# A change to a kernel

A Trainium2 kernel in raw Bass. Each change is traced through the code before it is run; then its result is given, and at the end why.

## The inputs

From the reference program:

~~~python
kernel_name = 'mk_adaln_ffn_d1_seqx_r4_50c2d7'
_drawn_inputs = setup_inputs
def setup_inputs(seed: int=0):
    np.random.seed(seed)
    _w = jnp.asarray
    def _rec_inputs():
        import jax
        import jax.numpy as jnp
        _rk = jax.random.key(seed)
        x = -1.394e-06 + 0.9999 * jax.random.normal(jax.random.fold_in(_rk, 1), (16, 256, 512), jnp.float32)
        _lenS = 256 - jax.random.randint(jax.random.fold_in(_rk, 7), (16,), 0, max(1, 256 // 4) + 1, jnp.int32)
        _lenS2 = 256 - jax.random.randint(jax.random.fold_in(_rk, 8), (16,), 0, max(1, 256 // 4) + 1, jnp.int32)
        cond_2048 = -0.00499425 + 1.0058 * jax.random.normal(jax.random.fold_in(_rk, 11), (16, 512), jnp.float32)
        return (x, cond_2048)
    x, cond_2048 = _rec_inputs()
    def _L0_cond_setup():
        import jax, jax.numpy as jnp
        import numpy as np
        B, T, D = (16, 128, 512)
        key = jax.random.key(seed)
        k0, k1, k2, k3 = jax.random.split(key, 4)
        scale = 1.0 / np.sqrt(D)
        return {'initial_state': jax.random.normal(k0, (B, D), jnp.float32), 'inputs': jax.random.normal(k1, (B, T, D), jnp.float32), 'W_ih': jax.random.normal(k2, (D, 3 * D), jnp.float32) * scale, 'W_hh': jax.random.normal(k3, (D, 3 * D), jnp.float32) * scale, 'b_ih': jnp.zeros((3 * D,), jnp.float32), 'b_hh': jnp.zeros((3 * D,), jnp.float32)}
    _L0_cond_all = _L0_cond_setup()
    _L0_cond_in = {k: v for k, v in _L0_cond_all.items() if k in ('W_ih', 'W_hh', 'b_ih', 'b_hh')}
    del _L0_cond_all
    def _L0_ffn_setup():
        import jax, jax.numpy as jnp
        import numpy as np
        NUM_EXPERTS = 16
        C = 1.0
        key = jax.random.key(seed)
        k1, k2, k3 = jax.random.split(key, 3)
        b, s, h = (4, 512, 512)
        return {'x': jax.random.normal(k1, (b, s, h), dtype=jnp.float32), 'router_w': jax.random.normal(k2, (h, NUM_EXPERTS), dtype=jnp.float32) * 0.02, 'router_b': jnp.zeros((NUM_EXPERTS,), dtype=jnp.float32), 'expert_w': jax.random.normal(k3, (h, h), dtype=jnp.float32) * 0.02, 'expert_b': jnp.zeros((h,), dtype=jnp.float32)}
    _L0_ffn_all = _L0_ffn_setup()
    _L0_ffn_in = {k: v for k, v in _L0_ffn_all.items() if k in ('router_w', 'router_b', 'expert_w', 'expert_b')}
    del _L0_ffn_all
    return {'x': x, 'cond_2048': cond_2048, 'L0_cond_W_ih': _L0_cond_in['W_ih'], 'L0_cond_W_hh': _L0_cond_in['W_hh'], 'L0_cond_b_ih': _L0_cond_in['b_ih'], 'L0_cond_b_hh': _L0_cond_in['b_hh'], 'L0_ffn_router_w': _L0_ffn_in['router_w'], 'L0_ffn_router_b': _L0_ffn_in['router_b'], 'L0_ffn_expert_w': _L0_ffn_in['expert_w'], 'L0_ffn_expert_b': _L0_ffn_in['expert_b']}
def setup_inputs(seed=0):
    import zlib
    import numpy as np
    out = dict(_drawn_inputs(seed))
    spreads = {'L0_cond_b_ih': (0.0, 0.8),
     'L0_cond_b_hh': (0.0, 0.8),
     'L0_ffn_router_b': (0.0, 0.8),
     'L0_ffn_expert_b': (0.0, 0.718)}
    factors = {'cond_2048': 8.0, 'L0_cond_W_hh': 4.561, 'L0_ffn_router_w': 3.627}
    for name, (base, spread) in spreads.items():
        noise = np.random.default_rng([zlib.crc32(name.encode()), seed]).standard_normal(out[name].shape)
        drawn = base * np.exp(spread * noise) if base else spread * noise
        out[name] = jnp.asarray(drawn.astype(out[name].dtype))
    for name, factor in factors.items():
        out[name] = (out[name] * factor).astype(out[name].dtype)
    return out
~~~

## The kernel

This version passes the check below.

~~~python
import concourse.bass as bass
from concourse import mybir
from contextlib import ExitStack
def gru_expert_choice_kernel(nc, x, cond, w_ih, w_hh, b_ih, b_hh, router_w, router_b, expert_w, expert_b, out):
    F32, I32 = mybir.dt.float32, mybir.dt.int32
    ALU = mybir.AluOpType
    ACT = mybir.ActivationFunctionType
    AX = mybir.AxisListType
    B, T, D = x.shape
    NE = router_w.shape[1]
    P = 128
    Q = 32
    J = P // Q
    K = D // P
    G = 3
    TT = P // B
    NT = T // TT
    BODY = 2 * TT
    TURNS = T // BODY
    CAP = (B * T) // NE
    NG = 4
    NI = NT // NG
    TOP_BIT = 29
    ROUNDS = (TOP_BIT + 1) // 2
    XS = 24
    PH = 8
    HALF = (slice(0, K // 2), slice(K // 2, K))
    x_tiles = x.rearrange("b (i t) d -> i t b d", t=TT)
    x_phases = x.rearrange("b (h i t) d -> h t b i d", t=TT, i=PH)
    out_tiles = out.rearrange("b (i t) d -> i t b d", t=TT)
    ctx = ExitStack()
    with ctx:
        def sb(name, shape, dt=F32):
            return ctx.enter_context(nc.sbuf_tensor(name, shape, dt))
        def pb(name, shape):
            return ctx.enter_context(nc.psum_tensor(name, shape, F32))
        def sem(name):
            return ctx.enter_context(nc.semaphore(name))
        whh = sb("whh", [P, K, G * D])
        wih = sb("wih", [P, K, G * D])
        we = sb("we", [P, K, D])
        WIN = P - NE
        wr_wide = sb("wr_wide", [P, K, WIN + P])
        wr_window = sb("wr_window", [P, K, P])
        be = sb("be", [P, D])
        br = sb("br", [P, 1])
        b_rows = sb("b_rows", [P, 2, Q])
        b_cols = sb("b_cols", [P, 2, Q])
        gate_bias = sb("gate_bias", [P, G, K])
        hn_bias = sb("hn_bias", [P, K, B])
        zeros = sb("zeros", [P, B])
        ident = sb("ident", [P, P])
        x_in = sb("x_in", [P, 2, D])
        xT = sb("xT", [P, K, P])
        giT = sb("giT", [P, 2, G, K, P])
        h0 = sb("h0", [P, P])
        hist = sb("hist", [P, 2, K, P])
        raw = sb("raw", [P, G, P])
        pre_rz = sb("pre_rz", [P, 2, K, B])
        th_rz = sb("th_rz", [P, 2, K, B, 2])
        hn_pair = sb("hn_pair", [P, K, B, 2])
        pre_n = sb("pre_n", [P, K, B, 2])
        n_t = sb("n_t", [P, K, B, 2])
        z_pair = sb("z_pair", [P, K, B, 2])
        half_h = sb("half_h", [P, K, B])
        state = sb("state", [P, 2, K, B, 2])
        ffn = sb("ffn", [P, NT, D])
        xs = sb("xs", [P, XS, D])
        free = [wih[:, c // 3, (c % 3) * D:(c % 3 + 1) * D] for c in range(3 * K)]
        S, chosen, above, tie, prefix, rank, zeros_w = (free[c] for c in range(7))
        junk = free[9:12]
        logits_T = free[8]
        scores = logits_T.rearrange("p (n e) -> p n e", e=NE)
        same_expert = sb("same_expert", [P, P])
        before = sb("before", [P, P])
        group_of = sb("group_of", [P, NI])
        row = sb("row", [P, NT])
        row_inv = sb("row_inv", [P, NT])
        thr = sb("thr", [P, 1], I32)
        cand = sb("cand", [P, 3], I32)
        steps = sb("steps", [P, 2, 3], I32)
        kept = sb("kept", [P, 1], I32)
        cnt = sb("cnt", [P, 3])
        reached = sb("reached", [P, 3])
        n_reached = sb("n_reached", [P, 1])
        need = sb("need", [P, 1])
        R = sb("R", [P, B])
        others = sb("others", [P, B])
        scan_b = sb("scan_b", [P, B])
        offset = sb("offset", [P, B])
        weight = sb("weight", [P, NG, NI])
        gh_ps = pb("gh_ps", [P, G, P])
        xT_ps = pb("xT_ps", [P, K, P])
        gi_ps = [pb(f"gi_ps{g}", [P, K, P]) for g in range(G)]
        ffn_ps = pb("ffn_ps", [P, D])
        log_ps = pb("log_ps", [P, NG, P])
        cnt_ps = pb("cnt_ps", [P, 4 * B])
        w_early = sem("w_early")
        w_late = sem("w_late")
        start_zeroed = sem("start_zeroed")
        h0_loaded = sem("h0_loaded")
        h0_turned = sem("h0_turned")
        ident_cleared = sem("ident_cleared")
        masks_step = sem("masks_step")
        masks_ready = sem("masks_ready")
        b_turned = sem("b_turned")
        bias_ready = sem("bias_ready")
        x_loaded = [sem(f"x_loaded{p}") for p in range(2)]
        xT_done = sem("xT_done")
        xT_ready = sem("xT_ready")
        gi_done = [sem(f"gi_done{g}") for g in range(G)]
        giT_ready = [sem(f"giT_ready{g}") for g in range(G)]
        gh_done = sem("gh_done")
        h_ready = [sem(f"h_ready{a}") for a in range(2)]
        raw_rz = [sem(f"raw_rz{a}") for a in range(2)]
        raw_n = [sem(f"raw_n{a}") for a in range(2)]
        pre_rz_ready = [sem(f"pre_rz_ready{a}") for a in range(2)]
        th_rz_ready = [sem(f"th_rz_ready{a}") for a in range(2)]
        hn_pair_ready = [sem(f"hn_pair_ready{a}") for a in range(2)]
        pre_n_ready = [sem(f"pre_n_ready{a}") for a in range(2)]
        n_ready = [sem(f"n_ready{a}") for a in range(2)]
        z_pair_ready = [sem(f"z_pair_ready{a}") for a in range(2)]
        half_h_ready = sem("half_h_ready")
        hist_ready = sem("hist_ready")
        ffn_done = sem("ffn_done")
        ffn_stored = sem("ffn_stored")
        br_ready = sem("br_ready")
        window_ready = sem("window_ready")
        log_done = sem("log_done")
        soft = sem("soft")
        soft_exp = sem("soft_exp")
        shifted = sem("shifted")
        cand_ready = sem("cand_ready")
        cnt_own = sem("cnt_own")
        cnt_all = sem("cnt_all")
        kept_ready = sem("kept_ready")
        reached_ready = sem("reached_ready")
        R_ready = sem("R_ready")
        R_summed = sem("R_summed")
        chosen_ready = sem("chosen_ready")
        weight_done = sem("weight_done")
        weight_ready = sem("weight_ready")
        xs_loaded = [sem(f"xs_loaded{p}") for p in range(NT // PH)]
        out_ready = sem("out_ready")
        stored = sem("stored")
        block = ctx.enter_context(nc.Block())
        @block.sync
        def _(sp):
            def load_x(n, parity):
                sp.dma_start(x_in[:, parity, :], x_tiles[n]).then_inc(x_loaded[parity], 16)
            load_x(0, 0)
            load_x(1, 1)
            sp.wait_ge(start_zeroed, 1)
            for kc in range(K):
                sp.dma_start(wih[:, kc, :], w_ih[kc * P:(kc + 1) * P, :]).then_inc(w_early, 16)
            for k in range(K):
                sp.dma_start(we[:, k, :], expert_w[k * P:(k + 1) * P, :]).then_inc(w_late, 16)
                sp.dma_start(wr_wide[:, k, WIN:WIN + NE], router_w[k * P:(k + 1) * P, :]).then_inc(w_late, 16)
            sp.dma_start(be[:, :], expert_b.partition_broadcast(P)).then_inc(w_late, 16)
            for i in range(NI):
                sp.dma_start(br[i * NE:(i + 1) * NE, :], router_b.rearrange("(e o) -> e o", o=1)).then_inc(w_late, 16)
            with sp.Fori(0, NT // 2 - 1) as m:
                for parity in range(2):
                    sp.wait_ge(xT_done, m * 2 + parity + 1)
                    load_x(m * 2 + parity + 2, parity)
            for ph in range(NT // PH):
                first_slot = ph * PH % XS
                if ph * PH >= XS:
                    sp.wait_ge(out_ready, ph * PH - XS + PH)
                for tt in range(TT):
                    sp.dma_start(xs[tt * B:(tt + 1) * B, first_slot:first_slot + PH, :],
                                 x_phases[ph, tt]).then_inc(xs_loaded[ph], 16)
            with sp.Fori(0, NT // 2) as m:
                sp.wait_ge(out_ready, m * 2 + 1)
                sp.dma_start(out_tiles[m * 2], ffn[:, m * 2, :]).then_inc(stored, 16)
            sp.wait_ge(stored, NT * 16)
        @block.gpsimd
        def _(pool):
            step = 0
            def select(out_, pattern, op, fill_, base, mult):
                nonlocal step
                if step:
                    pool.wait_ge(masks_step, step)
                step += 1
                nc.gpsimd.affine_select(out=out_, in_=out_, pattern=pattern, compare_op=op, fill=fill_,
                                        base=base, channel_multiplier=mult).then_inc(masks_step, 1)
            nc.gpsimd.memset(ident[:, :], 0.0).then_inc(ident_cleared, 1)
            nc.gpsimd.memset(same_expert[:, :], 0.0).then_inc(ident_cleared, 1)
            nc.gpsimd.memset(group_of[:, :], 1.0).then_inc(ident_cleared, 1)
            pool.wait_ge(ident_cleared, 3)
            select(ident[:, :], [[-1, P]], ALU.not_equal, 1.0, 0, 1)
            for i in range(NI):
                select(same_expert[:, :], [[0, NI], [-1, NE]], ALU.not_equal, 1.0, -NE * i, 1)
            select(group_of[:, :], [[-NE, NI]], ALU.is_ge, 0.0, 0, 1)
            select(group_of[:, :], [[NE, NI]], ALU.is_ge, 0.0, NE - 1, -1)
            pool.wait_ge(masks_step, step)
            nc.gpsimd.tensor_copy(before[:, :], same_expert[:, :]).then_inc(masks_step, 1)
            step += 1
            select(before[:, :], [[1, P]], ALU.is_gt, 0.0, 0, -1)
            pool.wait_ge(masks_step, step)
            nc.gpsimd.memset(zeros[:, :], 0.0).then_inc(masks_ready, 1)
        @block.scalar
        def _(act):
            act.wait_ge(start_zeroed, 1)
            for j in range(J):
                for n, b in enumerate((b_ih, b_hh)):
                    act.dma_start(b_rows[Q * j:Q * j + G * K, n, :],
                                  b.rearrange("(r j c) -> j r c", j=J, c=Q)[j]).then_inc(w_early, 16)
            for k in range(K):
                act.dma_start(whh[:, k, :], w_hh[k * P:(k + 1) * P, :]).then_inc(w_late, 16)
            for j in range(J):
                act.dma_start(h0[Q * j:Q * j + B, :],
                              cond.rearrange("b (k j c) -> j b k c", j=J, c=Q)[j]).then_inc(h0_loaded, 16)
            def evacuate_xT(n):
                act.wait_ge(xT_done, n + 1)
                nc.scalar.activation(xT[:, :, :], xT_ps[:, :, :], ACT.Copy).then_inc(xT_ready, 1)
            def evacuate_gi(n, parity, g):
                act.wait_ge(gi_done[g], n + 1)
                for k in range(K):
                    last = nc.scalar.activation(giT[:, parity, g, k, :], gi_ps[g][:, k, :], ACT.Identity,
                                                bias=gate_bias[:, g, k:k + 1])
                last.then_inc(giT_ready[g], 1)
            def tanh_rz(t, a):
                act.wait_ge(pre_rz_ready[a], t + 1)
                nc.scalar.activation(th_rz[:, :, HALF[a], :, 1], pre_rz[:, :, HALF[a], :], ACT.Tanh,
                                     scale=0.5).then_inc(th_rz_ready[a], 1)
            def tanh_n(t, a):
                act.wait_ge(pre_n_ready[a], t + 1)
                nc.scalar.activation(n_t[:, HALF[a], :, 1], pre_n[:, HALF[a], :, 1], ACT.Tanh).then_inc(n_ready[a], 1)
            def keep_state(t, s):
                act.wait_ge(h_ready[1], t + 2)
                nc.scalar.activation(hist[:, s // TT % 2, :, s % TT * B:(s % TT + 1) * B], state[:, s % 2, :, :, 1],
                                     ACT.Copy).then_inc(hist_ready, 1)
            def move_window(m, first):
                if not first:
                    act.wait_ge(log_done, m * 2)
                offset = WIN if first else WIN - m // 2 * NE
                nc.scalar.activation(wr_window[:, :, :], wr_wide[:, :, bass.ds(offset, P)],
                                     ACT.Copy).then_inc(window_ready, 1)
            def turn(m, first, last):
                for par in range(2):
                    i = m * 2 + par
                    for s in range(TT):
                        t = m * BODY + (par * TT + s)
                        has_next = not (last and par == 1)
                        if not (first and par == 0 and s == 0):
                            keep_state(m * BODY + (par * TT + s - 1), (par * TT + s - 1) % BODY)
                        if s == 0 and not (first and par == 0):
                            evacuate_gi(i, par, 2)
                        if s == 1 and has_next:
                            evacuate_xT(i + 1)
                        if s == 3 and par == 0:
                            if first:
                                act.wait_ge(w_late, (3 * J + 1 + NI) * 16)
                            move_window(m, first)
                        if s == 5 and has_next:
                            evacuate_gi(i + 1, 1 - par, 0)
                        if s == 7 and has_next:
                            evacuate_gi(i + 1, 1 - par, 1)
                        tanh_rz(t, 0)
                        tanh_n(t, 0)
                        tanh_rz(t, 1)
                        tanh_n(t, 1)
            evacuate_xT(0)
            act.wait_ge(bias_ready, 1)
            for g in range(G):
                evacuate_gi(0, 0, g)
            turn(0, True, False)
            with act.Fori(1, TURNS - 1) as m:
                turn(m, False, False)
            turn(TURNS - 1, False, True)
            keep_state(T - 1, BODY - 1)
            act.wait_ge(shifted, 1)
            nc.scalar.activation(scores, scores, ACT.Exp).then_inc(soft_exp, 1)
            with act.Fori(0, NT // 2) as m:
                act.wait_ge(out_ready, m * 2 + 2)
                act.dma_start(out_tiles[m * 2 + 1], ffn[:, m * 2 + 1, :]).then_inc(stored, 16)
        @block.tensor
        def _(pe):
            def transpose_x(n, parity, loads):
                pe.wait_ge(x_loaded[parity], loads)
                for kc in range(K):
                    mm = nc.tensor.transpose(xT_ps[:, kc, :], x_in[:, parity, kc * P:(kc + 1) * P], ident[:, :])
                mm.then_inc(xT_done, 1)
            def project(n, g, k, kc, prior):
                if g == 0 and k == 0 and kc == 0:
                    pe.wait_ge(xT_ready, n + 1)
                if k == 0 and kc == 0 and prior:
                    pe.wait_ge(giT_ready[g], n)
                first = g * D + k * P
                mm = nc.tensor.matmul(gi_ps[g][:, k, :], wih[:, kc, first:first + P], xT[:, kc, :], start=(kc == 0), stop=(kc == K - 1),
                                      skip_group_check=True)
                if k == K - 1 and kc == K - 1:
                    mm.then_inc(gi_done[g], 1)
            def expert(n, par, k, prior):
                if k == 0:
                    pe.wait_ge(hist_ready, n * TT + TT)
                    if prior:
                        pe.wait_ge(ffn_stored, n)
                mm = nc.tensor.matmul(ffn_ps[:, :], hist[:, par, k, :], we[:, k, :], start=(k == 0), stop=(k == K - 1))
                if k == K - 1:
                    mm.then_inc(ffn_done, 1)
            def router(n, par):
                pe.wait_ge(hist_ready, n * TT + TT)
                if par == 0:
                    pe.wait_ge(window_ready, n // 2 + 1)
                for k in range(K):
                    mm = nc.tensor.matmul(log_ps[:, n % NG, :], wr_window[:, k, :], hist[:, par, k, :],
                                          start=False, stop=(k == K - 1), skip_group_check=True)
                mm.then_inc(log_done, 1)
            def start_logits():
                nc.tensor.matmul(log_ps[:, :, :], ident[:, :], br[:, :].broadcast_to([P, NG * P]),
                                 start=True, stop=False, skip_group_check=True)
            def recurrent(t, par, s):
                for k in range(K):
                    if k % (K // 2) == 0:
                        pe.wait_ge(h_ready[k // (K // 2)], t + 1)
                    for j in range(J):
                        mm = nc.tensor.matmul(
                            gh_ps[Q * j:Q * j + B, :, :].rearrange("b g (k c) -> b (g k) c", c=Q),
                            state[:, 1 - s % 2, k, :, 1],
                            whh[:, k, :].rearrange("p (r j c) -> p j r c", j=J, c=Q)[:, j],
                            start=(k == 0), stop=(k == K - 1))
                mm.then_inc(gh_done, 1)
            GI = [(g, k, kc) for g in range(G) for k in range(K) for kc in range(K)]
            GI_STEPS = [0, 4, 4, 4, 9, 9, 9, 9]
            def turn(m, first, last):
                for par in range(2):
                    i = m * 2 + par
                    has_next = not (last and par == 1)
                    has_prior = not (first and par == 0)
                    at = 0
                    for s in range(TT):
                        recurrent(m * BODY + (par * TT + s), par, s)
                        if s == 0 and has_next:
                            transpose_x(i + 1, 1 - par, (m + par) * 16 + 16)
                        if s < K and has_prior:
                            expert(i - 1, 1 - par, s, not (first and par == 1))
                        if s == 0 and has_prior:
                            router(i - 1, 1 - par)
                        if has_next:
                            for g, k, kc in GI[at:at + GI_STEPS[s]]:
                                project(i + 1, g, k, kc, True)
                            at += GI_STEPS[s]
            pe.wait_ge(masks_ready, 1)
            transpose_x(0, 0, 16)
            pe.wait_ge(w_early, (K + 2 * J) * 16)
            for g, k, kc in GI:
                project(0, g, k, kc, False)
            pe.wait_ge(w_late, (3 * J + 1 + NI) * 16)
            start_logits()
            turn(0, True, False)
            with pe.Fori(1, TURNS - 1) as m:
                turn(m, False, False)
            turn(TURNS - 1, False, True)
            router(NT - 1, 1)
            for k in range(K):
                expert(NT - 1, 1, k, True)
            def sum_counts(r):
                pe.wait_ge(cnt_own, r + 1)
                nc.tensor.matmul(cnt_ps[:, 0:3], same_expert[:, :], cnt[:, :], start=True, stop=True).then_inc(cnt_all, 1)
            sum_counts(0)
            with pe.Fori(0, ROUNDS // 2) as r:
                sum_counts(r * 2 + 1)
                sum_counts(r * 2 + 2)
            sum_counts(ROUNDS)
            pe.wait_ge(R_ready, 1)
            nc.tensor.matmul(gi_ps[0][:, 0, 0:B], same_expert[:, :], R[:, :], start=True, stop=True)
            nc.tensor.matmul(gi_ps[1][:, 0, 0:B], before[:, :], R[:, :], start=True, stop=True).then_inc(R_summed, 1)
            pe.wait_ge(chosen_ready, 1)
            for g in range(NG):
                mm = nc.tensor.matmul(gi_ps[2][:, 0, g * NI:(g + 1) * NI],
                                      chosen[:, g * P:(g + 1) * P],
                                      group_of[:, :], start=True, stop=True, skip_group_check=True)
            mm.then_inc(weight_done, 1)
        @block.vector
        def _(dve):
            V = nc.vector
            V.memset(th_rz[:, :, :, :, :], 0.0)
            V.memset(n_t[:, :, :, :], 0.0)
            V.memset(b_rows[:, :, :], 0.0)
            V.memset(wr_wide[:, :, :], 0.0)
            V.memset(h0[:, :], 0.0).then_inc(start_zeroed, 1)
            V.memset(gh_ps[:, :, :], 0.0)
            dve.wait_ge(w_early, (K + 2 * J) * 16)
            V.transpose(b_cols[:, :, :], b_rows[:, :, :]).then_inc(b_turned, 1)
            dve.wait_ge(b_turned, 1)
            bi, bh = (b_cols[:, n, 0:G * K].rearrange("p (g k) -> p g k", g=G) for n in range(2))
            V.tensor_tensor(gate_bias[:, 0:2, :], bi[:, 0:2, :], bh[:, 0:2, :], ALU.add)
            V.scalar_tensor_tensor(gate_bias[:, 2, :], bh[:, 2, :], 0.5, bi[:, 2, :], ALU.mult, ALU.add)\
                .then_inc(bias_ready, 1)
            dve.wait_ge(masks_ready, 1)
            for k in range(K):
                V.tensor_scalar(hn_bias[:, k, :], zeros[:, :], bh[:, 2, k:k + 1], 0.5, ALU.add, ALU.mult)
            dve.wait_ge(h0_loaded, J * 16)
            V.transpose(raw[:, 0, :], h0[:, :]).then_inc(h0_turned, 1)
            dve.wait_ge(h0_turned, 1)
            first_state = raw[:, 0, :].rearrange("p (k q) -> p k q", q=Q)[:, :, 0:B]
            V.tensor_scalar(half_h[:, :, :], first_state, 0.5, None, ALU.mult).then_inc(half_h_ready, 1)
            for a in range(2):
                V.tensor_copy(state[:, 1, HALF[a], :, 1], first_state[:, HALF[a]]).then_inc(h_ready[a], 1)
            dve.wait_ge(w_late, (3 * J + 1 + NI) * 16)
            raw_k = raw[:, :, :].rearrange("p g (k q) -> p g k q", q=Q)
            def step(t, par, s):
                cols = slice(s * B, (s + 1) * B)
                def turned(gates, half, done=None):
                    ins = V.transpose(raw[:, gates, half], gh_ps[:, gates, half])
                    if done is not None:
                        ins.then_inc(done, 1)
                def add_gi_rz(a):
                    dve.wait_ge(raw_rz[a], t + 1)
                    V.tensor_tensor(pre_rz[:, :, HALF[a], :], raw_k[:, 0:2, HALF[a], 0:B], giT[:, par, 0:2, HALF[a], cols],
                                    ALU.add).then_inc(pre_rz_ready[a], 1)
                def half_hn(a):
                    V.scalar_tensor_tensor(hn_pair[:, HALF[a], :, 0], raw_k[:, 2, HALF[a], 0:B], 0.5,
                                           hn_bias[:, HALF[a], :], ALU.mult, ALU.add)
                def half_hn_and_gi(a):
                    V.scalar_tensor_tensor(hn_pair[:, HALF[a], :, 1], raw_k[:, 2, HALF[a], 0:B], 0.5,
                                           giT[:, par, 2, HALF[a], cols], ALU.mult, ALU.add).then_inc(hn_pair_ready[a], 1)
                def pairs(buf, a):
                    return buf[:, HALF[a]].rearrange("p k b two -> p (k b two)")
                def sum_n(a):
                    V.tensor_tensor_scan(pairs(pre_n, a), pairs(th_rz[:, 0], a), pairs(hn_pair, a), 0.0,
                                         ALU.mult, ALU.add).then_inc(pre_n_ready[a], 1)
                def z_parts(a):
                    V.tensor_scalar(z_pair[:, HALF[a], :, 0], th_rz[:, 1, HALF[a], :, 1], -0.5, 0.5, ALU.mult, ALU.add)
                    V.scalar_tensor_tensor(z_pair[:, HALF[a], :, 1], th_rz[:, 1, HALF[a], :, 1], 1.0,
                                           half_h[:, HALF[a], :], ALU.add, ALU.mult).then_inc(z_pair_ready[a], 1)
                def new_state(a):
                    dve.wait_ge(n_ready[a], t + 1)
                    V.tensor_tensor_scan(pairs(state[:, s % 2], a), pairs(n_t, a), pairs(z_pair, a), 0.0,
                                         ALU.mult, ALU.add).then_inc(h_ready[a], 1)
                half = (slice(0, P // 2), slice(P // 2, P))
                dve.wait_ge(gh_done, t + 1)
                turned(slice(0, 2), half[0], raw_rz[0])
                turned(slice(2, 3), half[0], raw_n[0])
                add_gi_rz(0)
                dve.wait_ge(raw_n[0], t + 1)
                half_hn(0)
                half_hn_and_gi(0)
                turned(slice(0, 1), half[1])
                dve.wait_ge(hn_pair_ready[0], t + 1)
                turned(slice(2, 3), half[1])
                dve.wait_ge(th_rz_ready[0], t + 1)
                sum_n(0)
                z_parts(0)
                turned(slice(1, 2), half[1], raw_rz[1])
                dve.wait_ge(z_pair_ready[0], t + 1)
                half_hn(1)
                new_state(0)
                add_gi_rz(1)
                half_hn_and_gi(1)
                dve.wait_ge(hn_pair_ready[1], t + 1)
                dve.wait_ge(th_rz_ready[1], t + 1)
                sum_n(1)
                z_parts(1)
                dve.wait_ge(z_pair_ready[1], t + 1)
                new_state(1)
                dve.wait_ge(h_ready[1], t + 2)
                V.tensor_scalar(half_h[:, :, :], state[:, s % 2, :, :, 1], 0.5, None, ALU.mult).then_inc(half_h_ready, 1)
            def store_ffn(n, c):
                half = slice(c * D // 2, (c + 1) * D // 2)
                if c == 0:
                    dve.wait_ge(ffn_done, n + 1)
                ins = V.tensor_tensor(ffn[:, n, half], ffn_ps[:, half], be[:, half], ALU.add)
                if c == 1:
                    ins.then_inc(ffn_stored, 1)
            def turn(m, first, last):
                for par in range(2):
                    i = m * 2 + par
                    for g in range(G):
                        dve.wait_ge(giT_ready[g], i + 1)
                    for s in range(TT):
                        step(m * BODY + (par * TT + s), par, s)
                        if not (first and par == 0):
                            if s in (4, 5):
                                store_ffn(i - 1, s - 4)
            turn(0, True, False)
            with dve.Fori(1, TURNS - 1) as m:
                turn(m, False, False)
            turn(TURNS - 1, False, True)
            chain = 0
            def link(ins):
                nonlocal chain
                chain += 1
                ins.then_inc(soft, 1)
                dve.wait_ge(soft, chain)
            dve.wait_ge(log_done, NT)
            link(V.transpose(logits_T, log_ps[:, :, :]))
            link(V.tensor_reduce(row[:, :], scores, AX.X, ALU.max))
            V.tensor_tensor(scores, scores, row[:, :].unsqueeze(2).broadcast_to([P, NT, NE]), ALU.subtract)\
                .then_inc(shifted, 1)
            V.memset(zeros_w, 0.0)
            V.memset(thr[:, :], 0)
            for c in range(3):
                V.memset(cand[:, c:c + 1], (c + 1) << TOP_BIT - 1)
                V.memset(steps[:, 0, c:c + 1], (c + 1) << TOP_BIT - 1)
            dve.wait_ge(soft_exp, 1)
            link(V.tensor_reduce(row[:, :], scores, AX.X, ALU.add))
            link(V.reciprocal(row_inv[:, :], row[:, :]))
            link(V.tensor_tensor(scores, scores, row_inv[:, :].unsqueeze(2).broadcast_to([P, NT, NE]), ALU.mult))
            link(V.transpose(S, logits_T))
            def refine(r, new, old, first=False):
                if not first:
                    dve.wait_ge(cnt_all, r)
                    V.tensor_scalar(reached[:, :], cnt_ps[:, 0:3], float(CAP), None, ALU.is_ge, ALU.add,
                                    accum_out=n_reached[:, :]).then_inc(reached_ready, 1)
                    dve.wait_ge(reached_ready, r)
                    V.tensor_tensor(kept[:, :], n_reached[:, :], steps[:, old, 0:1], ALU.mult).then_inc(kept_ready, 1)
                    dve.wait_ge(kept_ready, r)
                    V.scalar_tensor_tensor(cand[:, :], steps[:, new, :], kept[:, :], thr[:, :].broadcast_to([P, 3]),
                                           ALU.bitwise_or, ALU.bitwise_or).then_inc(cand_ready, 1)
                    dve.wait_ge(cand_ready, r)
                for c in range(3):
                    last = V.tensor_scalar(junk[c], S, cand[:, c:c + 1].bitcast(F32), None, ALU.is_ge, ALU.add,
                                           accum_out=cnt[:, c:c + 1])
                last.then_inc(cnt_own, 1)
                if not first:
                    V.tensor_tensor(thr[:, :], thr[:, :], kept[:, :], ALU.bitwise_or)
                V.tensor_scalar(steps[:, 1 - new, :], steps[:, new, :], 2, None, ALU.logical_shift_right)
            refine(0, 0, 1, True)
            store_ffn(NT - 1, 0)
            store_ffn(NT - 1, 1)
            with dve.Fori(0, ROUNDS // 2) as r:
                refine(r * 2 + 1, 1, 0)
                refine(r * 2 + 2, 0, 1)
            dve.wait_ge(ffn_stored, NT)
            dve.wait_ge(cnt_all, ROUNDS)
            link(V.tensor_scalar(reached[:, :], cnt_ps[:, 0:3], float(CAP), None, ALU.is_ge, ALU.add,
                                 accum_out=n_reached[:, :]))
            link(V.tensor_tensor(kept[:, :], n_reached[:, :], steps[:, 0, 0:1], ALU.mult))
            link(V.tensor_tensor(thr[:, :], thr[:, :], kept[:, :], ALU.bitwise_or))
            thr_f = thr[:, :].bitcast(F32)
            by_token = "p (b g t) -> p b g t"
            S_by_token = S.rearrange("p (g t b) -> p b g t", g=NG, b=B)
            V.tensor_scalar(above.rearrange(by_token, b=B, g=NG), S_by_token, thr_f, None, ALU.is_gt, ALU.add,
                            accum_out=cnt[:, 0:1]).then_inc(cnt_own, 1)
            link(V.tensor_scalar(tie.rearrange(by_token, b=B, g=NG), S_by_token, thr_f, None, ALU.is_equal))
            V.tensor_reduce(R[:, :], tie.rearrange("p (b n) -> p b n", b=B), AX.X, ALU.add).then_inc(R_ready, 1)
            link(V.tensor_tensor_scan(prefix, tie, zeros_w, 0.0, ALU.add, ALU.add))
            dve.wait_ge(cnt_all, ROUNDS + 1)
            V.tensor_scalar(need[:, :], cnt_ps[:, 0:1], -1.0, float(CAP), ALU.mult, ALU.add)
            dve.wait_ge(R_ready, 1)
            dve.wait_ge(R_summed, 1)
            link(V.tensor_tensor(others[:, :], gi_ps[0][:, 0, 0:B], R[:, :], ALU.subtract))
            link(V.tensor_tensor_scan(scan_b[:, :], others[:, :], zeros[:, :], 0.0, ALU.add, ALU.add))
            link(V.tensor_tensor(offset[:, :], scan_b[:, :], others[:, :], ALU.subtract))
            link(V.tensor_tensor(offset[:, :], gi_ps[1][:, 0, 0:B], offset[:, :], ALU.add))
            link(V.tensor_tensor(rank.rearrange("p (b n) -> p b n", b=B), prefix.rearrange("p (b n) -> p b n", b=B),
                                 offset[:, :].unsqueeze(2).broadcast_to([P, B, NG * TT]), ALU.add))
            link(V.scalar_tensor_tensor(rank, rank, need[:, :], tie, ALU.is_le, ALU.mult))
            link(V.tensor_tensor(above, above, rank, ALU.add))
            V.tensor_tensor(chosen.rearrange("p (g t b) -> p b g t", g=NG, b=B), S_by_token,
                            above.rearrange(by_token, b=B, g=NG), ALU.mult).then_inc(chosen_ready, 1)
            dve.wait_ge(weight_done, 1)
            link(V.tensor_copy(weight[:, :, :], gi_ps[2][:, 0, 0:NG * NI].rearrange("p (g i) -> p g i", g=NG)))
            for ph in range(NT // PH):
                dve.wait_ge(xs_loaded[ph], TT * 16)
                for o in range(PH):
                    n = ph * PH + o
                    V.scalar_tensor_tensor(ffn[:, n, :], ffn[:, n, :], weight[:, n % NG, n // NG:n // NG + 1],
                                           xs[:, n % XS, :], ALU.mult, ALU.add).then_inc(out_ready, 1)
_INS = ["x", "cond_2048", "L0_cond_W_ih", "L0_cond_W_hh", "L0_cond_b_ih", "L0_cond_b_hh", "L0_ffn_router_w",
        "L0_ffn_router_b", "L0_ffn_expert_w", "L0_ffn_expert_b"]
def kernel(**inputs):
    import numpy as _np
    import concourse.bacc as _bacc
    from concourse import mybir as _mybir
    from concourse.bass_utils import run_bass_kernel_spmd as _run
    nc = _bacc.Bacc("TRN2", target_bir_lowering=False, num_devices=1)
    arrays, args = {}, []
    for name in _INS:
        a = _np.ascontiguousarray(inputs[name])
        arrays[f"in_{name}"] = a
        args.append(nc.dram_tensor(f"in_{name}", a.shape, _mybir.dt.from_np(a.dtype), kind="ExternalInput").ap())
    shape = inputs["x"].shape
    args.append(nc.dram_tensor("out", shape, _mybir.dt.from_np(_np.dtype("float32")), kind="ExternalOutput").ap())
    gru_expert_choice_kernel(nc, *args)
    r = _run(nc, [arrays], core_ids=[0])
    return r.results[0]["out"]
~~~

## The check

Each version is built for the chip and then run in the instruction-level simulator with its race detector on. The run must end, and the outputs must be finite and agree with the reference within bounds. A version can fail by a data race, a semaphore race, a deadlock, NaN or inf, wrong values, a read of memory that it has not written, or a refusal by the build. The simulator fills memory that was never written with NaN and refuses most reads of bytes that still belong to an earlier tile.

## Change 1, to the kernel above

~~~diff
--- before.py
+++ after.py
@@ -89,12 +89,12 @@
         scan_b = sb("scan_b", [P, B])
         offset = sb("offset", [P, B])
         weight = sb("weight", [P, NG, NI])
-        gh_ps = pb("gh_ps", [P, G, P])
+        gh_ps = [pb(f"gh_ps{p}", [P, G, P]) for p in range(2)]
         xT_ps = pb("xT_ps", [P, K, P])
         gi_ps = [pb(f"gi_ps{g}", [P, K, P]) for g in range(G)]
         ffn_ps = pb("ffn_ps", [P, D])
         log_ps = pb("log_ps", [P, NG, P])
-        cnt_ps = pb("cnt_ps", [P, 4 * B])
+        cnt_ps = gi_ps[0][:, 1, :]
         w_early = sem("w_early")
         w_late = sem("w_late")
         start_zeroed = sem("start_zeroed")
@@ -300,14 +300,16 @@
                 mm = nc.tensor.matmul(ffn_ps[:, :], hist[:, par, k, :], we[:, k, :], start=(k == 0), stop=(k == K - 1))
                 if k == K - 1:
                     mm.then_inc(ffn_done, 1)
-            def router(n, par):
-                pe.wait_ge(hist_ready, n * TT + TT)
-                if par == 0:
-                    pe.wait_ge(window_ready, n // 2 + 1)
-                for k in range(K):
+            def router(n, par, chunks):
+                if chunks[0] == 0:
+                    pe.wait_ge(hist_ready, n * TT + TT)
+                    if par == 0:
+                        pe.wait_ge(window_ready, n // 2 + 1)
+                for k in chunks:
                     mm = nc.tensor.matmul(log_ps[:, n % NG, :], wr_window[:, k, :], hist[:, par, k, :],
                                           start=False, stop=(k == K - 1), skip_group_check=True)
-                mm.then_inc(log_done, 1)
+                if chunks[-1] == K - 1:
+                    mm.then_inc(log_done, 1)
             def start_logits():
                 nc.tensor.matmul(log_ps[:, :, :], ident[:, :], br[:, :].broadcast_to([P, NG * P]),
                                  start=True, stop=False, skip_group_check=True)
@@ -317,13 +319,13 @@
                         pe.wait_ge(h_ready[k // (K // 2)], t + 1)
                     for j in range(J):
                         mm = nc.tensor.matmul(
-                            gh_ps[Q * j:Q * j + B, :, :].rearrange("b g (k c) -> b (g k) c", c=Q),
+                            gh_ps[s % 2][Q * j:Q * j + B, :, :].rearrange("b g (k c) -> b (g k) c", c=Q),
                             state[:, 1 - s % 2, k, :, 1],
                             whh[:, k, :].rearrange("p (r j c) -> p j r c", j=J, c=Q)[:, j],
                             start=(k == 0), stop=(k == K - 1))
                 mm.then_inc(gh_done, 1)
             GI = [(g, k, kc) for g in range(G) for k in range(K) for kc in range(K)]
-            GI_STEPS = [0, 4, 4, 4, 9, 9, 9, 9]
+            GI_STEPS = [0, 4, 5, 5, 9, 9, 8, 8]
             def turn(m, first, last):
                 for par in range(2):
                     i = m * 2 + par
@@ -336,8 +338,8 @@
                             transpose_x(i + 1, 1 - par, (m + par) * 16 + 16)
                         if s < K and has_prior:
                             expert(i - 1, 1 - par, s, not (first and par == 1))
-                        if s == 0 and has_prior:
-                            router(i - 1, 1 - par)
+                        if s < 2 and has_prior:
+                            router(i - 1, 1 - par, ((0, 1, 2), (3,))[s])
                         if has_next:
                             for g, k, kc in GI[at:at + GI_STEPS[s]]:
                                 project(i + 1, g, k, kc, True)
@@ -353,7 +355,7 @@
             with pe.Fori(1, TURNS - 1) as m:
                 turn(m, False, False)
             turn(TURNS - 1, False, True)
-            router(NT - 1, 1)
+            router(NT - 1, 1, range(K))
             for k in range(K):
                 expert(NT - 1, 1, k, True)
             def sum_counts(r):
@@ -365,11 +367,11 @@
                 sum_counts(r * 2 + 2)
             sum_counts(ROUNDS)
             pe.wait_ge(R_ready, 1)
-            nc.tensor.matmul(gi_ps[0][:, 0, 0:B], same_expert[:, :], R[:, :], start=True, stop=True)
-            nc.tensor.matmul(gi_ps[1][:, 0, 0:B], before[:, :], R[:, :], start=True, stop=True).then_inc(R_summed, 1)
+            nc.tensor.matmul(gi_ps[1][:, 0, 0:B], same_expert[:, :], R[:, :], start=True, stop=True)
+            nc.tensor.matmul(gi_ps[2][:, 0, 0:B], before[:, :], R[:, :], start=True, stop=True).then_inc(R_summed, 1)
             pe.wait_ge(chosen_ready, 1)
             for g in range(NG):
-                mm = nc.tensor.matmul(gi_ps[2][:, 0, g * NI:(g + 1) * NI],
+                mm = nc.tensor.matmul(xT_ps[:, 0, g * NI:(g + 1) * NI],
                                       chosen[:, g * P:(g + 1) * P],
                                       group_of[:, :], start=True, stop=True, skip_group_check=True)
             mm.then_inc(weight_done, 1)
@@ -381,7 +383,8 @@
             V.memset(b_rows[:, :, :], 0.0)
             V.memset(wr_wide[:, :, :], 0.0)
             V.memset(h0[:, :], 0.0).then_inc(start_zeroed, 1)
-            V.memset(gh_ps[:, :, :], 0.0)
+            for p in range(2):
+                V.memset(gh_ps[p][:, :, :], 0.0)
             dve.wait_ge(w_early, (K + 2 * J) * 16)
             V.transpose(b_cols[:, :, :], b_rows[:, :, :]).then_inc(b_turned, 1)
             dve.wait_ge(b_turned, 1)
@@ -404,7 +407,7 @@
             def step(t, par, s):
                 cols = slice(s * B, (s + 1) * B)
                 def turned(gates, half, done=None):
-                    ins = V.transpose(raw[:, gates, half], gh_ps[:, gates, half])
+                    ins = V.transpose(raw[:, gates, half], gh_ps[s % 2][:, gates, half])
                     if done is not None:
                         ins.then_inc(done, 1)
                 def add_gi_rz(a):
@@ -433,22 +436,23 @@
                 half = (slice(0, P // 2), slice(P // 2, P))
                 dve.wait_ge(gh_done, t + 1)
                 turned(slice(0, 2), half[0], raw_rz[0])
+                add_gi_rz(0)
                 turned(slice(2, 3), half[0], raw_n[0])
-                add_gi_rz(0)
                 dve.wait_ge(raw_n[0], t + 1)
                 half_hn(0)
                 half_hn_and_gi(0)
+                dve.wait_ge(hn_pair_ready[0], t + 1)
                 turned(slice(0, 1), half[1])
-                dve.wait_ge(hn_pair_ready[0], t + 1)
-                turned(slice(2, 3), half[1])
                 dve.wait_ge(th_rz_ready[0], t + 1)
                 sum_n(0)
                 z_parts(0)
+                dve.wait_ge(z_pair_ready[0], t + 1)
                 turned(slice(1, 2), half[1], raw_rz[1])
-                dve.wait_ge(z_pair_ready[0], t + 1)
+                add_gi_rz(1)
+                new_state(0)
+                turned(slice(2, 3), half[1], raw_n[1])
+                dve.wait_ge(raw_n[1], t + 1)
                 half_hn(1)
-                new_state(0)
-                add_gi_rz(1)
                 half_hn_and_gi(1)
                 dve.wait_ge(hn_pair_ready[1], t + 1)
                 dve.wait_ge(th_rz_ready[1], t + 1)
@@ -542,10 +546,10 @@
             V.tensor_scalar(need[:, :], cnt_ps[:, 0:1], -1.0, float(CAP), ALU.mult, ALU.add)
             dve.wait_ge(R_ready, 1)
             dve.wait_ge(R_summed, 1)
-            link(V.tensor_tensor(others[:, :], gi_ps[0][:, 0, 0:B], R[:, :], ALU.subtract))
+            link(V.tensor_tensor(others[:, :], gi_ps[1][:, 0, 0:B], R[:, :], ALU.subtract))
             link(V.tensor_tensor_scan(scan_b[:, :], others[:, :], zeros[:, :], 0.0, ALU.add, ALU.add))
             link(V.tensor_tensor(offset[:, :], scan_b[:, :], others[:, :], ALU.subtract))
-            link(V.tensor_tensor(offset[:, :], gi_ps[1][:, 0, 0:B], offset[:, :], ALU.add))
+            link(V.tensor_tensor(offset[:, :], gi_ps[2][:, 0, 0:B], offset[:, :], ALU.add))
             link(V.tensor_tensor(rank.rearrange("p (b n) -> p b n", b=B), prefix.rearrange("p (b n) -> p b n", b=B),
                                  offset[:, :].unsqueeze(2).broadcast_to([P, B, NG * TT]), ALU.add))
             link(V.scalar_tensor_tensor(rank, rank, need[:, :], tie, ALU.is_le, ALU.mult))
@@ -553,7 +557,7 @@
             V.tensor_tensor(chosen.rearrange("p (g t b) -> p b g t", g=NG, b=B), S_by_token,
                             above.rearrange(by_token, b=B, g=NG), ALU.mult).then_inc(chosen_ready, 1)
             dve.wait_ge(weight_done, 1)
-            link(V.tensor_copy(weight[:, :, :], gi_ps[2][:, 0, 0:NG * NI].rearrange("p (g i) -> p g i", g=NG)))
+            link(V.tensor_copy(weight[:, :, :], xT_ps[:, 0, 0:NG * NI].rearrange("p (g i) -> p g i", g=NG)))
             for ph in range(NT // PH):
                 dve.wait_ge(xs_loaded[ph], TT * 16)
                 for o in range(PH):
~~~

### Trace

1. Hunks in order.
   - `gh_ps` becomes a list of two [128, 3, 128] PSUM tensors. `cnt_ps` stops being a tensor and becomes the view `gi_ps[0][:, 1, :]`.
   - `router` takes `chunks`. Its waits sit on the first chunk and its `log_done` increment on the last.
   - `recurrent` writes `gh_ps[s % 2]`. `GI_STEPS` becomes [0,4,5,5,9,9,8,8].
   - Router calls: chunks (0,1,2) at s=0, (3,) at s=1, and `range(K)` at the tail.
   - The R sums move to `gi_ps[1]` and `gi_ps[2]`, and the weight sum moves to `xT_ps`.
   - The vector engine clears both `gh_ps` buffers, and `turned` reads `gh_ps[s % 2]`.
   - `step` is reordered: `add_gi_rz(0)` earlier, the n-gate transpose of the upper half after `new_state(0)`, with new use of `raw_n[1]`.
   - The tail reads follow the moved sums.

2. PSUM room. Tensors now: 2 gh, xT, 3 gi, ffn, log, which is 8 tensors of at most 2 KiB for 8 banks. Before: gh, xT, 3 gi, ffn, log, cnt, also 8. Bytes are 2·1536 + 6·2048 = 15,360 of 16,384. Could `gh_ps1` straddle a bank? The passing kernel's `start_logits` writes all 512 columns of `log_ps` in one matmul, after a 1536-byte tensor was allocated. The Trainium skill's PSUM page limits a matmul output to one bank, so allocation must have placed `log_ps` on a bank boundary. One bank per tensor fits exactly.

3. Who initialises `gh_ps[0]` and `gh_ps[1]`? Each quadrant's matmul writes 16 rows of 32, while the transposes read all 32. `V.memset(gh_ps[p][:, :, :], 0.0)` runs for p=0 and 1 and covers the other rows. PE's first `recurrent` waits for `h_ready[0] >= 1`, raised by a later vector copy behind waits on `b_turned` and `h0_turned`. Both buffers are cleared before any matmul. The `start=(k == 0)` flag clears bits, not data, so the zero rows survive.

4. Buffer parity. TT = 128/16 = 8, so s%2 equals t%2 across tiles and loop trips. Step t=7 uses buffer 1 and t=8 (s=0) uses buffer 0. In a loop body m=1, t=16 uses 0 and t=31 uses 1; the tail turn starts again at 0. Writer and reader use the same static s, and `gh_done >= t+1` separates them.

5. Can PE overwrite a buffer still being read? `recurrent(t+1)` starts after `h_ready[0] >= t+2`, raised by `new_state(0)` of step t. The vector engine may then still run `turned(slice(2, 3), half[1], raw_n[1])`, reading buffer t%2, while PE writes buffer (t+1)%2, another bank. `recurrent(t+2)` writes buffer t%2, but needs `h_ready[0] >= t+3`, raised at step t+1. Step t already waited on `raw_n[1] >= t+1`, so that read had completed. With a single buffer this late transpose would race; the second buffer closes it.

6. Semaphore `raw_n[1]`. `raw_n` was created for a in range(2). Its only increment is now the upper n transpose, once per step, and its only wait is `raw_n[1], t + 1`. At t=0, 16 and 255 the needed values are 1, 17 and 256, each supplied immediately before the wait.

7. Read-after-write in the new vector order. The vector engine page warns that its drain does not protect same-engine reads.
   - `add_gi_rz(0)` waits `raw_rz[0]`, raised by the transpose of both gates.
   - `half_hn(0)` follows `raw_n[0]`.
   - `sum_n(0)` reads both `hn_pair` columns. The wait on `hn_pair_ready[0]`, raised by the second writer, now precedes `turned(slice(0, 1), half[1])`; the first writer is older in the strict FIFO.
   - `add_gi_rz(1)` reads r and z upper halves. r was transposed earlier, z raises `raw_rz[1]`, and the wait is inside `add_gi_rz`.
   - `new_state(0)` reads `z_pair` after `z_pair_ready[0]`.
   - `half_hn(1)` and `half_hn_and_gi(1)` come after `raw_n[1]`, and `sum_n(1)` after `hn_pair_ready[1]`.
   - `half_h`, written at the end of step t-1, is read by `z_parts(0)` after waits on several later vector instructions.
   Every new adjacency has a wait.

8. Overwrites across engines. `pre_rz` lower half at step t: its ACT reader of t-1 raised `th_rz_ready[0]`, which step t-1 waited for. ACT rewrites `th_rz` upper half after `pre_rz_ready[1] >= t+1`; its readers at t-1 are followed by `z_pair_ready[1]`, waited. `pre_n` and `n_t` close the same way through `n_ready` and `pre_n_ready`. `state[s%2]` is written by `new_state(0)` after `n_ready[0] >= t+1`; ACT issued `keep_state(t-1)` before that tanh, so the older `keep_state(t-2)` read is past. PE's read of that state ended with `gh_done >= t+1`.

9. Could the reordering deadlock? ACT per step needs pre_rz 0, pre_n 0, pre_rz 1, pre_n 1 in that order. The vector engine supplies `add_gi_rz(0)`, `sum_n(0)`, `add_gi_rz(1)`, then waits `n_ready[0]`, which needs only the first two. `sum_n(1)` follows. No cycle.

10. `GI_STEPS` sums to 48. Cumulative: 0,4,9,14,23,32,40,48. Gate 0 (index 0–15) finishes at s=4, gate 1 at s=5, gate 2 at s=7. ACT waits at s=5, s=7 and the next tile's s=0, as its own `gi_done` waits require. PE begins gate 2 at s=6, waiting for `giT_ready[2] >= i+1`, given by ACT at s=0 of tile i. Each evacuation and each refill stay serialised per bank by `gi_done` and `giT_ready`.

11. Router split. For i=1: chunks 0–2 at s=0 after `hist_ready >= 8` and `window_ready >= 1`, then chunk 3 at s=1 raises `log_done`. ACT's `move_window(1)` waits `log_done >= 2`, raised at s=1 of tile 2, before ACT's s=3. Does a `start=True` between the chunks clear log bits? The PSUM page says it clears only the bank × quadrants written; the interleaved matmuls target gh, xT, ffn and gi banks. Does ACT overwrite `hist[1-par]` during chunk 3? Its next write there belongs to the following tile. `range(K)` supports indexing, so the tail call raises the last `log_done`, total NT.

12. Count alias. `sum_counts` writes `gi_ps[0]` columns 128–130 after `cnt_own`, itself after the vector engine's `giT_ready[0] >= NT` wait, so ACT's evacuation is complete. The view is written on all 128 partitions before `cnt_all` permits its read. A sliced access pattern is already sliced again elsewhere (`bi[:, 0:2, :]`).

13. Tail banks. Could the R sums collide with the `need` read? They now write `gi_ps[1]` and `gi_ps[2]`, while `need` reads `gi_ps[0]`. Both bank evacuations precede `R_ready` through `giT_ready`. The weight sums write `xT_ps` after `chosen_ready`; its last ACT read raised `xT_ready`, which PE waited on. The vector reads are renamed consistently: others from `gi_ps[1]`, offset from `gi_ps[2]`, weight from `xT_ps`.

14. Weighing. The riskiest new access is the upper n transpose after `new_state(0)` has released PE; `gh_ps[s % 2]` closes it, with the `raw_n[1]` wait guarding reuse two steps later. Next is the `gi_ps[0]` alias, closed by moving the R sums out of that bank. No fault stands; the residual risk is PSUM placement, which step 2 supports. The forecast is a pass.

Verdict before the run: it passes the check (chance of passing: 92 in 100).

### Result

The version passed the check.

## Why change 1 passed

A near version failed with a data race:

~~~text
PsumBankConflict: PSUM bank conflict (core 0): DVE READ(gi_ps0) and the earlier PE WRITE(gi_ps0) both use PSUM bank 3, partitions 0-31, and nothing orders them: the earlier instruction is PE instruction #6034 and engine DVE is only synchronized with PE instructions through #6033.
Prior Instruction I-2291 :  PE Matmult wait:S[R_ready]>=1 out=[dt.float32@gi_ps0_set:[[512, 128], [1, 16]]] in=[dt.float32@R_set:[[16, 128], [1, 16]], dt.float32@same_expert_set:[[128, 128], [1, 128]]] start_tensor_calc=True stop_tensor_calc=True tile_size=(128, 128) tile_position=(0, 0) 
[cut]
~~~

From that version to this one:

~~~diff
--- before.py
+++ after.py
@@ -368,9 +368,9 @@
             sum_counts(ROUNDS)
             pe.wait_ge(R_ready, 1)
-            nc.tensor.matmul(gi_ps[0][:, 0, 0:B], same_expert[:, :], R[:, :], start=True, stop=True)
-            nc.tensor.matmul(gi_ps[1][:, 0, 0:B], before[:, :], R[:, :], start=True, stop=True).then_inc(R_summed, 1)
+            nc.tensor.matmul(gi_ps[1][:, 0, 0:B], same_expert[:, :], R[:, :], start=True, stop=True)
+            nc.tensor.matmul(gi_ps[2][:, 0, 0:B], before[:, :], R[:, :], start=True, stop=True).then_inc(R_summed, 1)
             pe.wait_ge(chosen_ready, 1)
             for g in range(NG):
-                mm = nc.tensor.matmul(gi_ps[2][:, 0, g * NI:(g + 1) * NI],
+                mm = nc.tensor.matmul(xT_ps[:, 0, g * NI:(g + 1) * NI],
                                       chosen[:, g * P:(g + 1) * P],
                                       group_of[:, :], start=True, stop=True, skip_group_check=True)
@@ -547,8 +547,8 @@
             dve.wait_ge(R_ready, 1)
             dve.wait_ge(R_summed, 1)
-            link(V.tensor_tensor(others[:, :], gi_ps[0][:, 0, 0:B], R[:, :], ALU.subtract))
+            link(V.tensor_tensor(others[:, :], gi_ps[1][:, 0, 0:B], R[:, :], ALU.subtract))
             link(V.tensor_tensor_scan(scan_b[:, :], others[:, :], zeros[:, :], 0.0, ALU.add, ALU.add))
             link(V.tensor_tensor(offset[:, :], scan_b[:, :], others[:, :], ALU.subtract))
-            link(V.tensor_tensor(offset[:, :], gi_ps[1][:, 0, 0:B], offset[:, :], ALU.add))
+            link(V.tensor_tensor(offset[:, :], gi_ps[2][:, 0, 0:B], offset[:, :], ALU.add))
             link(V.tensor_tensor(rank.rearrange("p (b n) -> p b n", b=B), prefix.rearrange("p (b n) -> p b n", b=B),
                                  offset[:, :].unsqueeze(2).broadcast_to([P, B, NG * TT]), ALU.add))
@@ -558,5 +558,5 @@
                             above.rearrange(by_token, b=B, g=NG), ALU.mult).then_inc(chosen_ready, 1)
             dve.wait_ge(weight_done, 1)
-            link(V.tensor_copy(weight[:, :, :], gi_ps[2][:, 0, 0:NG * NI].rearrange("p (g i) -> p g i", g=NG)))
+            link(V.tensor_copy(weight[:, :, :], xT_ps[:, 0, 0:NG * NI].rearrange("p (g i) -> p g i", g=NG)))
             for ph in range(NT // PH):
                 dve.wait_ge(xs_loaded[ph], TT * 16)
~~~

The easiest place to break was the new alias `cnt_ps = gi_ps[0][:, 1, :]`, which puts the counts in the bank of `gi_ps[0]`.

After the last `sum_counts`, the vector engine waits `cnt_all, ROUNDS + 1` and reads `cnt_ps[:, 0:1]` for `need`. PE meanwhile waits only `R_ready`, raised by the `tensor_reduce` before that read. Nothing orders PE's R matmul against the `need` read; `R_summed` is waited on only after it.

In the near version the first R matmul wrote `gi_ps[0][:, 0, 0:B]`: other columns, same bank. The message shows this: a DVE READ of gi_ps0 against the PE Matmult that waits `R_ready` and reads `R_set` and `same_expert_set`. The DVE read is `need`: the vector engine was synchronised only through the instruction before that matmul, the last count, and its one other later read of `gi_ps[0]` in the near version, `others`, waits `R_summed`.

The passing version writes that sum to `gi_ps[1][:, 0, 0:B]`, and `before` to `gi_ps[2]`; the weight sum goes to `xT_ps`. PE then touches the `gi_ps[0]` bank no more after the last count. The deciding rule is the PSUM page's: two engines must be kept apart by bank × quadrant, not by address. The message applies it.

On a chip. No chip run of this version is shown, and a pass in the simulator leaves that open.

The trace in hindsight. Step 13 decided it: R sums in `gi_ps[1]` and `gi_ps[2]`, `need` in `gi_ps[0]`. It did not spell out that only `R_ready` gates PE there.

In step 12, "`sum_counts` writes `gi_ps[0]` columns 128–130" holds, recounted as 1·128 + 0 to 2. `GI_STEPS` recounts to 48 and PSUM to 15,360 bytes. Step 11 is too wide in "the interleaved matmuls target gh, xT, ffn and gi banks": between the chunks only `recurrent` and `expert` run, on the gh and ffn banks, since `transpose_x` comes before the first chunks and `GI_STEPS[0]` is 0; its conclusion stands. 

Step 2 rested on an inference about bank placement; the build and pass settle that the eight tensors fit. The simulator's pass also settles the reordered waits for this check.

To carry over. When a PSUM result is moved into a bank that other results use, list every later access of that bank by another engine and find the semaphore that orders each pair, even when the columns differ.
